# A change to a kernel

A Trainium2 kernel in raw Bass. Each change is traced through the code before it is run; then its result is given, and at the end why.

## The inputs

From the reference program:

~~~python
kernel_name = 'mk_seq_preln_d1_jaxref_r8_e2c8a8'
~~~

The reference program's inputs, by name, type and shape:

~~~text
L0_attn_x: float32 [8, 256, 128]
L0_attn_Wqkv: float32 [3072, 128]
L0_attn_bqkv: float32 [3072]
L0_attn_Wout: float32 [128, 1024]
L0_attn_bout: float32 [128]
L0_attn_rel_k_emb: float32 [129, 64]
L0_attn_rel_v_emb: float32 [129, 64]
L0_attn_alphas_raw: float32 [3, 16]
L0_ffn_base_w: float32 [128, 128]
L0_ffn_base_b: float32 [128]
L0_ffn_lora_A: float32 [128, 8]
L0_ffn_lora_B: float32 [8, 8, 128]
L0_ffn_router_w: float32 [8, 128]
L0_ffn_router_b: float32 [8]
~~~

## The kernel

This version passes the check below. Parts that the changes do not touch are left out, as marked.

~~~python
import numpy as np
import concourse.bass as bass
from concourse import mybir
from contextlib import ExitStack
def preln_attention_ffn(nc: bass.Bass, x_d, wqkv_d, bv_d, wout_d, bout_d, relk_d, relv_d, alphas_d,
                        wffn_d, bffn_d, lorab_d, out_d):
    f32, bf16 = mybir.dt.float32, mybir.dt.bfloat16
    ALU, ACT = mybir.AluOpType, mybir.ActivationFunctionType
    AX = mybir.AxisListType
    B, N, DIM = x_d.shape
    P = 128
    DH = relv_d.shape[1]
    VOCAB = relv_d.shape[0]
    MAXREL = (VOCAB - 1) // 2
    NP = wqkv_d.shape[0]
    H = 2 * NP
    ORDER = alphas_d.shape[1] // H
    TOPK = 32
    ROUNDS = TOPK // 8
    SCALE = DH ** -0.5
    E_ = 8
    R_ = lorab_d.shape[0] // E_
    SCALING = 16 / R_
    EPS = 1e-5
    T = N // P
    TILES = B * T
    HEADS = B * H
    BODY = 4
    ITS = HEADS // BODY
    LOW = -3.0e38
    WIN = 192
    EXT = 2 * P + MAXREL - 1
    EDGE0, EDGE1 = MAXREL - 1, P - 1
    FFN = DIM + E_ + R_
    LATE = P + 2 * ORDER
    xT_d = nc.dram_tensor("xT_scratch", (P, B * N), f32).ap()
    cols_d = nc.dram_tensor("cols_scratch", (P, NP * 4), f32).ap()
    late_d = nc.dram_tensor("late_scratch", (NP, LATE), f32).ap()
    band_d = [nc.dram_tensor(f"band_scratch{i}", (P, T * EXT), f32).ap() for i in range(BODY)]
    diag_d = [nc.dram_tensor(f"diag_scratch{i}", (P, T * 2 * P), f32).ap() for i in range(BODY)]
    ctx = ExitStack()
    with ctx:
        def sb(name, shape, dt=f32):
            return ctx.enter_context(nc.sbuf_tensor(name, shape, dt))
        def sem(name):
            return ctx.enter_context(nc.semaphore(name))
        ident = sb("ident", [P, P])
        ones = sb("ones", [P, P])
        tri0 = sb("tri0", [DH, DH])
        tri1 = sb("tri1", [P, P])
        relk = sb("relk", [P, VOCAB])
# ... lines 52 to 71 left out
        late = [sb(f"late{i}", [P, LATE]) for i in range(2)]
        q_sb = [sb(f"q_sb{i}", [P, N]) for i in range(2)]
        k_sb = [sb(f"k_sb{i}", [P, N + 2 * MAXREL]) for i in range(2)]
        v_sb = [sb(f"v_sb{i}", [P, T, P]) for i in range(2)]
        band = [sb(f"band{i}", [P, T * EXT]) for i in range(BODY)]
        skew = [sb(f"skew{i}", [P, T, WIN]) for i in range(BODY)]
# ... lines 78 to 83 left out
        a_sb = [sb(f"a_sb{i}", [P, T, N]) for i in range(BODY)]
        aT = [sb(f"aT{i}", [P, T, N]) for i in range(2)]
        diag = [sb(f"diag{i}", [P, T, P]) for i in range(BODY)]
        diagT = [sb(f"diagT{i}", [P, N]) for i in range(2)]
        tail0 = [sb(f"tail0_{i}", [DH, P]) for i in range(2)]
        tail1 = [sb(f"tail1_{i}", [P, P]) for i in range(2)]
        tailx = sb("tailx", [DH, DH])
        v1 = [sb(f"v1_{i}", [P, T, DH]) for i in range(2)]
        v2 = [sb(f"v2_{i}", [P, T, DH]) for i in range(2)]
        u1 = [sb(f"u1_{i}", [P, T, DH]) for i in range(2)]
        u2 = [sb(f"u2_{i}", [P, T, DH]) for i in range(2)]
        u3 = [sb(f"u3_{i}", [P, T, DH]) for i in range(2)]
# ... lines 96 to 116 left out
        def pb(name):
            return ctx.enter_context(nc.psum_tensor(name, [P, 512], f32))
        ps_s = [pb("ps_s0"), pb("ps_s1")]
        ps_t = [pb("ps_t0"), pb("ps_t1")]
        ps_qk, ps_p, ps_gv, ps_r = pb("ps_qk"), pb("ps_p"), pb("ps_gv"), pb("ps_r")
        ps_g, ps_v = ps_gv[:, 0:N], ps_gv[:, N:2 * N]
# ... lines 123 to 138 left out
        qk_ready, qk_saved = sem("qk_ready"), sem("qk_saved")
        v_ready, v_saved, v_biased = sem("v_ready"), sem("v_saved"), sem("v_biased")
        p_ready, band_saved, edges = sem("p_ready"), sem("band_saved"), sem("edges")
        band_out = [sem(f"band_out{i}") for i in range(BODY)]
        skew_in = [sem(f"skew_in{i}") for i in range(BODY)]
        s_ready = sem("s_ready")
# ... lines 145 to 147 left out
        normed = sem("normed")
        diag_out = [sem(f"diag_out{i}") for i in range(BODY)]
        diag_in = [sem(f"diag_in{i}") for i in range(BODY)]
        t_ready, t_saved = sem("t_ready"), sem("t_saved")
        g_ready, g_saved = sem("g_ready"), sem("g_saved")
        tails = sem("tails")
        r1_ready, r2_ready, r3_ready = sem("r1_ready"), sem("r2_ready"), sem("r3_ready")
        r1_saved, r2_saved, r3_saved = sem("r1_saved"), sem("r2_saved"), sem("r3_saved")
        u_done = sem("u_done")
# ... lines 157 to 171 left out
        def sweep(eng, slot):
            for it in (-1, 0, 1):
                for s in range(BODY):
                    slot(it, s)
            with eng.Fori(2, ITS - 2) as it:
                for s in range(BODY):
                    slot(it, s)
            for it in (ITS - 2, ITS - 1, ITS):
                for s in range(BODY):
                    slot(it, s)
        def there(it, s):
            return not isinstance(it, int) or 0 <= BODY * it + s < HEADS
        def wait(eng, semaphore, each, it, s):
            if not isinstance(it, int) or BODY * it + s >= 0:
                eng.wait_ge(semaphore, it * (BODY * each) + (s + 1) * each)
        def wait_pair(eng, semaphore, each, it, s):
            if not isinstance(it, int) or BODY * it + s >= 0:
                eng.wait_ge(semaphore, it * (2 * each) + (s // 2 + 1) * each)
        def wait_dma(eng, ring, it, s):
            if not isinstance(it, int) or BODY * it + s >= 0:
                eng.wait_ge(ring[s % BODY], it * 16 + (s // BODY + 1) * 16)
        def wait_pair_dma(eng, ring, each, it, s):
            if not isinstance(it, int) or BODY * it + s >= 0:
                p = s // 2
                eng.wait_ge(ring[p % 2], it * each + (p // 2 + 1) * each)
        def batches(eng, body):
            body(0)
            with eng.Fori(1, B) as b:
                body(b)
        def reach(eng, semaphore, value):
            if not isinstance(value, int) or value > 0:
                eng.wait_ge(semaphore, value)
        def settle(eng):
            eng.sem_inc(passed)
        CONSTS = 13
        @block.sync
        def _(sp):
            sp.dma_start(x_sb[:], x_d.rearrange("b (t p) d -> p (b t) d", p=P)).then_inc(x_in, 16)
            for dst, src in ((relk[0:DH, :], relk_d), (relk[DH:P, :], relk_d), (relv[:], relv_d[0:P, :]),
# ... lines 211 to 216 left out
                             (bffn[:], bffn_d.to_broadcast([P, DIM + E_])), (lorab[:], lorab_d)):
                sp.dma_start(dst, src).then_inc(consts_in, 16)
            sp.wait_ge(made, 6)
            for i in range(BODY):
                sp.dma_start(diag_d[i], zeros[:]).then_inc(scratch_zero, 16)
            sp.wait_ge(tables, 1)
            sp.dma_start(cols_d, colt[:].rearrange("p h c -> p (h c)")).then_inc(tables_out, 16)
# ... lines 224 to 229 left out
            def load_pair(it, s):
                par = (s // 2) % 2
                pair = it * 2 + s // 2
                hp, b = pair % NP, pair // NP
                wait_pair(sp, v_ready, 1, it, s - 4)
                settle(sp)
                wait_pair(sp, qk_saved, 4, it, s - 4)
                settle(sp)
                sp.dma_start(w_sb[par][:], wqkv_d[bass.ds(hp, 1), :, 0:3 * P].rearrange("h p c -> p (h c)")
                             ).then_inc(pair_in[par], 16)
                sp.dma_start(cols[par][:], cols_d[:, bass.ds(hp * 4, 4)]).then_inc(pair_in[par], 16)
                sp.dma_start(xT[par][:], xT_d[:, bass.ds(b * N, N)]).then_inc(pair_in[par], 16)
            def load_late(it, s):
                par = (s // 2) % 2
                hp = (it * 2 + s // 2) % NP
                wait_pair(sp, v_biased, 1, it, s - 4)
                settle(sp)
                wait(sp, u_done, 2, it, s - 3)
                settle(sp)
                sp.dma_start(late[par][:], late_d[bass.ds(hp, 1), :].to_broadcast([P, LATE])
                             ).then_inc(late_in[par], 16)
            load_pair(0, 0)
            def slot(it, s):
                if there(it, s - 1):
                    r = (s - 1) % BODY
                    wait(sp, normed, T, it, s - 1)
                    settle(sp)
                    wait_dma(sp, diag_in, it, s - 1 - BODY)
                    src = a_sb[r][:].rearrange("p t n -> p (t n)")
                    src = bass.AP(src.tensor, 0, [[T * N, P], [N + MAXREL, T], [1, WIN]])
                    dst = bass.AP(diag_d[r].tensor, MAXREL, [[T * 2 * P, P], [WIN, T], [1, WIN]])
                    sp.dma_start(dst, src).then_inc(diag_out[r], 16)
                if there(it, s + 2):
                    r = (s + 2) % BODY
                    wait_dma(sp, band_out, it, s + 2)
                    settle(sp)
                    wait(sp, s_ready, 1, it, s + 2 - BODY)
                    src = bass.AP(band_d[r].tensor, P - 1, [[T * EXT - 1, P], [EXT, T], [1, WIN]])
                    sp.dma_start(skew[r][:], src).then_inc(skew_in[r], 16)
                if there(it, s - 1):
                    r = (s - 1) % BODY
                    wait_dma(sp, diag_out, it, s - 1)
                    settle(sp)
                    wait(sp, g_ready, 1, it, s - 1 - BODY)
                    src = bass.AP(diag_d[r].tensor, 0, [[T * 2 * P + 1, P], [2 * P, T], [1, P]])
                    sp.dma_start(diag[r][:], src).then_inc(diag_in[r], 16)
                if s % 2 == 0 and there(it, s):
                    load_late(it, s)
                if there(it, s + 3):
                    r = (s + 3) % BODY
                    wait(sp, edges, 4, it, s + 3)
                    settle(sp)
                    wait_dma(sp, skew_in, it, s + 3 - BODY)
                    sp.dma_start(band_d[r], band[r][:]).then_inc(band_out[r], 16)
                if s % 2 == 0 and there(it, s + 6):
                    load_pair(it, s + 6)
            sweep(sp, slot)
            def send(b):
                for t in range(T):
                    reach(sp, o_done, b * T + (t + 1))
                    settle(sp)
                    sp.dma_start(out_d[bass.ds(b, 1), t * P:(t + 1) * P, :].rearrange("b p d -> p (b d)"),
                                 o_sb[t][:]).then_inc(out_sent[t], 16)
# ... lines 293 to 296 left out
        def _(pool):
            nc.gpsimd.memset(ones[:], 1.0).then_inc(made, 1)
            pool.wait_ge(made, 1)
            nc.gpsimd.affine_select(out=ident[:], in_=ones[:], compare_op=ALU.is_equal, fill=0.0, base=0,
                                    pattern=[[-1, P]], channel_multiplier=1).then_inc(made, 1)
# ... lines 302 to 305 left out
            for i in range(2):
                last = nc.gpsimd.memset(tail0[i][:], 0.0)
            last.then_inc(made, 1)
            nc.gpsimd.memset(zeros[:], 0.0).then_inc(made, 1)
            pool.wait_ge(x_in, 16)
            pool.wait_ge(consts_in, 16 * CONSTS)
            pool.wait_ge(made, 6)
            def slot(it, s):
                if there(it, s - 1):
                    r, par = (s - 1) % BODY, (s - 1) % 2
                    wait(pool, rinv_done, 1, it, s - 1)
                    settle(pool)
                    for t in range(T):
                        nc.gpsimd.tensor_scalar(a_sb[r][:, t, :], a_sb[r][:, t, :], rinv[par][:, t:t + 1], 1.0,
                                                ALU.mult, ALU.mult).then_inc(normed, 1)
                if there(it, s - 2):
                    par = s % 2
                    wait(pool, t_saved, 1, it, s - 2)
                    wait(pool, r1_ready, 1, it, s - 4)
                    wait(pool, tails, 4, it, s - 3)
                    nc.gpsimd.tensor_tensor(tail0[par][:, DH:P], aT[par][0:DH, 0, DH:P], tri0[:],
                                            ALU.mult).then_inc(tails, 1)
                    nc.gpsimd.tensor_tensor(tail1[par][:], aT[par][:, 0, P:2 * P], tri1[:],
                                            ALU.mult).then_inc(tails, 1)
                    nc.gpsimd.tensor_tensor(tailx[:], aT[par][0:DH, 1, P + DH:2 * P], tri0[:],
                                            ALU.mult).then_inc(tails, 1)
                    pool.wait_ge(tails, it * (4 * BODY) + (4 * (s - 2) + 3))
                    nc.gpsimd.tensor_tensor(tail1[par][0:DH, DH:P], tail1[par][0:DH, DH:P], tailx[:],
                                            ALU.add).then_inc(tails, 1)
                if there(it, s - 3):
                    par = (s - 3) % 2
                    wait(pool, u_done, 2, it, s - 3)
                    wait(pool, summed, 2, it, s - 4)
                    nc.gpsimd.tensor_tensor(u12[:], u1[par][:], u2[par][:], ALU.add).then_inc(summed, 1)
                    pool.wait_ge(summed, it * (2 * BODY) + (2 * (s - 3) + 1))
                    settle(pool)
                    nc.gpsimd.tensor_tensor(res[:, bass.ds(it * BODY + (s - 3), 1), :, :].rearrange("p k t d -> p (k t d)"),
                                            u12[:].rearrange("p t d -> p (t d)"),
                                            u3[par][:].rearrange("p t d -> p (t d)"), ALU.add).then_inc(summed, 1)
                if s % 2 == 1 and there(it, s - 1):
                    par = ((s - 1) // 2) % 2
                    wait_pair(pool, v_saved, 1, it, s - 1)
                    wait_pair_dma(pool, late_in, 16, it, s - 1)
                    nc.gpsimd.tensor_tensor(v_sb[par][:], v_sb[par][:],
                                            late[par][:, 0:P].unsqueeze(1).to_broadcast([P, T, P]),
                                            ALU.add).then_inc(v_biased, 1)
                if there(it, s + 3):
                    r = (s + 3) % BODY
                    wait(pool, band_saved, 1, it, s + 3)
                    settle(pool)
                    for t, left in ((0, EDGE0), (1, EDGE1)):
                        o, right = t * EXT, EXT - VOCAB - left
                        for a, n, c in ((o, left, o + left), (o + left + VOCAB, right, o + left + VOCAB - 1)):
                            nc.gpsimd.tensor_scalar(band[r][:, a:a + n], ones[:, 0:n], band[r][:, c:c + 1], 1.0,
                                                    ALU.mult, ALU.mult).then_inc(edges, 1)
            sweep(pool, slot)
            pool.wait_ge(xn_done, TILES)
            nc.gpsimd.tensor_tensor(x_sb[:], x_sb[:], bout[:].unsqueeze(1).to_broadcast([P, TILES, DIM]),
                                    ALU.add).then_inc(xb_done, 1)
            pool.wait_ge(summed, 2 * HEADS)
            def gather(b):
                for t in range(T):
                    reach(pool, rT_ready, (b - 1) * (2 * T) + (2 * t + 2))
                    nc.gpsimd.tensor_copy(rcur[t][:], res[:, bass.ds(b * H, H), t, :]).then_inc(rcur_done, 1)
            batches(pool, gather)
        @block.scalar
        def _(act):
            act.wait_ge(consts_in, 16 * CONSTS)
            nc.scalar.activation(late_sb[:, :, P:LATE], al_sb[:].rearrange("p (h c) -> p h c", h=NP), ACT.Exp,
                                 scale=-1.0).then_inc(alpha_exp, 1)
            act.wait_ge(dve_p, 2 * TILES + 1)
            nc.scalar.activation(std[:], mv[:, :, 1], ACT.Sqrt).then_inc(std_done, 1)
            for g in range(TILES // 4):
                act.wait_ge(xnT_ready, g + 1)
                nc.scalar.copy(xnT[:, g * 4 * P:(g + 1) * 4 * P], ps_s[g % 2][:]).then_inc(xnT_saved, 1)
            def slot(it, s):
                if there(it, s - 2):
                    par = s % 2
                    wait(act, g_ready, 1, it, s - 2)
                    wait(act, r1_ready, 1, it, s - 4)
                    nc.scalar.copy(diagT[par][:], ps_g).then_inc(g_saved, 1)
                if there(it, s):
                    par = s % 2
                    wait(act, nmax_done, 1, it, s)
                    wait(act, masked, T, it, s - 2)
                    for t in range(T):
                        nc.scalar.activation(e_sb[par][:, t, :], ps_s[par][:, t * N:(t + 1) * N], ACT.Exp,
                                             bias=nmax[par][:, t:t + 1], scale=1.0).then_inc(exp_done, 1)
                if there(it, s - 1):
                    par = (s - 1) % 2
                    wait(act, t_ready, 1, it, s - 1)
                    wait(act, r3_ready, 1, it, s - 3)
                    wait(act, tails, 4, it, s - 3)
                    nc.scalar.copy(aT[par][:].rearrange("p c n -> p (c n)"), ps_t[par][:]).then_inc(t_saved, 1)
                if there(it, s + 3):
                    r = (s + 3) % BODY
                    wait(act, p_ready, 1, it, s + 3)
                    wait_dma(act, band_out, it, s + 3 - BODY)
                    dst = bass.AP(band[r][:].tensor, EDGE0, [[T * EXT, P], [EXT + EDGE1 - EDGE0, T], [1, VOCAB]])
                    nc.scalar.copy(dst, ps_p[:, 0:T * VOCAB].rearrange("p (t c) -> p t c", t=T)).then_inc(band_saved, 1)
                def alpha(j):
                    c = P + (s % 2) * ORDER + j
                    return late[((s - 2) // 2) % 2][:, c:c + 1]
                flat = "p t d -> p (t d)"
                if there(it, s - 2):
                    par = s % 2
                    wait(act, r1_ready, 1, it, s - 2)
                    wait(act, summed, 2, it, s - 4)
                    if s % 2 == 0:
                        wait_pair_dma(act, late_in, 16, it, s - 2)
                    nc.scalar.copy(v1[par][:].rearrange(flat), ps_r[:, 0:P]).then_inc(r1_saved, 1)
                if s % 2 == 0 and there(it, s + 4):
                    par = (s // 2) % 2
                    wait_pair(act, qk_ready, 1, it, s + 4)
                    wait(act, s_ready, 1, it, s + 1)
                    c = cols[par]
                    nc.scalar.activation(q_sb[par][:], ps_qk[:, 0:N], ACT.Identity, bias=c[:, 0:1],
                                         scale=1.0).then_inc(qk_saved, 1)
                    for a, n, src, col in ((0, MAXREL, 0, 2), (MAXREL, N, 0, 1), (MAXREL + N, MAXREL, N - MAXREL, 3)):
                        nc.scalar.activation(k_sb[par][:, a:a + n], ps_qk[:, N + src:N + src + n], ACT.Identity,
                                             bias=c[:, col:col + 1], scale=SCALE).then_inc(qk_saved, 1)
                if there(it, s - 2):
                    par = s % 2
                    wait(act, r2_ready, 1, it, s - 2)
                    nc.scalar.copy(v2[par][:].rearrange(flat), ps_r[:, P:2 * P]).then_inc(r2_saved, 1)
                    wait(act, r1_saved, 1, it, s - 2)
                    nc.scalar.activation(u1[par][:].rearrange(flat), v1[par][:].rearrange(flat), ACT.Copy,
                                         scale=alpha(0)).then_inc(u_done, 1)
                if s % 2 == 1 and there(it, s + 1):
                    par = ((s + 1) // 2) % 2
                    wait_pair(act, v_ready, 1, it, s + 1)
                    wait(act, r1_ready, 1, it, s - 2)
                    nc.scalar.copy(v_sb[par][:].rearrange("p t d -> p (t d)"), ps_v).then_inc(v_saved, 1)
                if there(it, s - 2):
                    par = s % 2
                    wait(act, r3_ready, 1, it, s - 2)
                    nc.scalar.activation(u3[par][:].rearrange(flat), ps_r[:, 2 * P:3 * P], ACT.Copy,
                                         scale=alpha(2)).then_inc(r3_saved, 1)
                    wait(act, r2_saved, 1, it, s - 2)
                    nc.scalar.activation(u2[par][:].rearrange(flat), v2[par][:].rearrange(flat), ACT.Copy,
                                         scale=alpha(1)).then_inc(u_done, 1)
            sweep(act, slot)
            def save_res(b):
                for t in range(T):
                    for half in range(2):
                        reach(act, y_ready, (b - 1) * T + (t + 1))
                        act.wait_ge(rT_ready, b * (2 * T) + (2 * t + half + 1))
                        nc.scalar.copy(rT[t][:, half * NP // 2:(half + 1) * NP // 2, :].rearrange("p h n -> p (h n)"),
                                       ps_s[half][:]).then_inc(rT_saved, 1)
# ... lines 455 to 457 left out
            def second(b):
                for t in range(T):
                    act.wait_ge(ynT_ready, b * T + (t + 1))
                    nc.scalar.copy(ynT[t][:], ps_t[t][:, 0:P]).then_inc(ynT_saved, 1)
                    act.wait_ge(lmax_done, b * T + (t + 1))
                    nc.scalar.activation(gate[t][:], base[t][:, DIM:DIM + E_], ACT.Exp, bias=lmax[t][:, 0:1],
                                         scale=1.0, accum_out=gsum[t][:, 0:1]).then_inc(gate_exp, 1)
                    act.wait_ge(zT_ready, b * T + (t + 1))
                    nc.scalar.mul(zT[t][:], ps_t[t][0:E_ * R_, P:2 * P], SCALING).then_inc(zT_saved, 1)
            batches(act, second)
        @block.vector
        def _(dve):
            steps = [0]
            def own(ins):
                steps[0] += 1
                ins.then_inc(dve_p, 1)
                dve.wait_ge(dve_p, steps[0])
# ... lines 475 to 493 left out
            for t in range(T):
                last = nc.vector.memset(z_sb[t][:], 0.0)
            last.then_inc(tables, 1)
            dve.wait_ge(std_done, 1)
            own(nc.vector.reciprocal(rstd[:], std[:]))
# ... lines 499 to 501 left out
            STEPS = T * (2 * ROUNDS - 1)
            def slot(it, s):
                if not there(it, s):
                    return
                par, r = s % 2, s % BODY
                m = top8[par]
                def own_step(i):
                    dve.wait_ge(top_step, i + 1)
                wait(dve, s_ready, 1, it, s)
                settle(dve)
                if there(it, s - 1):
                    dve.wait_ge(top_step, STEPS)
                    dve.sem_clear(top_step)
                step = 0
                for n in range(ROUNDS):
                    for t in range(T):
                        src = ps_s[par][:, t * N:(t + 1) * N] if n == 0 else work[t][:, (n - 1) % 2, :]
                        if n:
                            own_step(step - T)
                        nc.vector.max(m[:, t, 8 * n:8 * n + 8], src).then_inc(top_step, 1)
                        step += 1
                    if n < ROUNDS - 1:
                        for t in range(T):
                            src = ps_s[par][:, t * N:(t + 1) * N] if n == 0 else work[t][:, (n - 1) % 2, :]
                            own_step(step - T)
                            nc.vector.match_replace(work[t][:, n % 2, :], m[:, t, 8 * n:8 * n + 8], src,
                                                    LOW).then_inc(top_step, 1)
                            step += 1
                    if n == 0:
                        wait(dve, exp_done, T, it, s - 2)
                        nc.vector.tensor_scalar(nmax[par][:], m[:, :, 0], -1.0, None, ALU.mult).then_inc(nmax_done, 1)
                wait(dve, exp_done, T, it, s)
                wait(dve, t_ready, 1, it, s - BODY)
                wait_dma(dve, diag_out, it, s - BODY)
                wait(dve, normed, T, it, s - 2)
                for t in range(T):
                    own_step(step - T + t)
                    nc.vector.scalar_tensor_tensor(a_sb[r][:, t, :], ps_s[par][:, t * N:(t + 1) * N],
                                                   m[:, t, TOPK - 1:TOPK], e_sb[par][:, t, :], ALU.is_ge, ALU.mult,
                                                   accum_out=rsum[par][:, t:t + 1]).then_inc(masked, 1)
                wait(dve, masked, T, it, s)
                nc.vector.reciprocal(rinv[par][:], rsum[par][:]).then_inc(rinv_done, 1)
# ... lines 544 to 546 left out
            def add_attention(b):
                for t in range(T):
# ... lines 549 to 559 left out
                    settle(dve)
                    nc.vector.tensor_copy(mv[:, bass.ds(i, 1), :].rearrange("p i d -> p (i d)"), agg[t][:]).then_inc(dve_p, 1)
                    dve.wait_ge(dve_p, b * (3 * T) + (base_steps + 3 * t + 3))
            batches(dve, add_attention)
            nc.vector.tensor_scalar(mv[:, :, 1], mv[:, :, 1], EPS, None, ALU.add).then_inc(y_stats, 1)
            dve.wait_ge(std2_done, 1)
            base2 = base_steps + 3 * TILES
            nc.vector.reciprocal(rstd[:], std[:]).then_inc(dve_p, 1)
            dve.wait_ge(dve_p, base2 + 1)
            def second(b):
                for t in range(T):
# ... lines 571 to 573 left out
                    nc.vector.tensor_scalar(yn[t][:], y, mv[:, bass.ds(i, 1), 0:1].rearrange("p i d -> p (i d)"),
                                            rstd[:, bass.ds(i, 1)], ALU.subtract, ALU.mult).then_inc(yn_done, 1)
                    dve.wait_ge(f_ready, b * T + (t + 1))
                    nc.vector.tensor_tensor(base[t][:, 0:DIM + E_], ps_f[t][:, 0:DIM + E_], bffn[:],
                                            ALU.add).then_inc(dve_p, 1)
                    nc.vector.tensor_copy(base[t][:, DIM + E_:FFN], ps_f[t][:, DIM + E_:FFN]).then_inc(dve_p, 1)
                    dve.wait_ge(dve_p, b * (3 * T) + (k0 + 2))
                    nc.vector.tensor_reduce(lmax[t][:], base[t][:, DIM:DIM + E_], AX.X, ALU.max, negate=True).then_inc(lmax_done, 1)
                    dve.wait_ge(gate_exp, b * T + (t + 1))
                    nc.vector.reciprocal(gsum[t][:, 1:2], gsum[t][:, 0:1]).then_inc(dve_p, 1)
                    dve.wait_ge(dve_p, b * (3 * T) + (k0 + 3))
                    nc.vector.tensor_scalar(gbf[t][:], gate[t][:], gsum[t][:, 1:2], None, ALU.mult).then_inc(f_saved, 1)
                    dve.wait_ge(f_saved, b * T + (t + 1))
                    nc.vector.tensor_tensor(z_sb[t][:, 0:E_ * R_].rearrange("p (e r) -> p e r", e=E_), gbf[t][:].unsqueeze(2).to_broadcast([P, E_, R_]),
                                            base[t][:, DIM + E_:FFN].unsqueeze(1).to_broadcast([P, E_, R_]),
                                            ALU.mult).then_inc(z_done, 1)
                    dve.wait_ge(l_ready, b * T + (t + 1))
                    nc.vector.tensor_tensor(base[t][:, 0:DIM], base[t][:, 0:DIM], y, ALU.add).then_inc(y_done, 1)
                    dve.wait_ge(y_done, b * T + (TILES + t + 1))
                    reach(dve, out_sent[t], b * 16)
                    nc.vector.tensor_tensor(o_sb[t][:], ps_y[t][:, 0:P], base[t][:, 0:DIM],
                                            ALU.add).then_inc(o_done, 1)
            batches(dve, second)
        @block.tensor
        def _(pe):
            mm, transpose = nc.tensor.matmul, nc.tensor.transpose
            pe.wait_ge(made, 6)
            for g in range(TILES // 4):
# ... lines 602 to 604 left out
                for i in range(4):
                    last = transpose(ps_s[g % 2][:, i * P:(i + 1) * P], xn[:, 4 * g + i, :], ident[:])
                last.then_inc(xnT_ready, 1)
            pe.wait_ge(xnT_saved, TILES // 4)
            pe.wait_ge(tables, 1)
            def slot(it, s):
                if there(it, s + 1):
                    j = s + 1
                    par, r, pair, h = j % 2, j % BODY, (j // 2) % 2, (j % 2) * DH
                    wait_dma(pe, skew_in, it, j)
                    wait(pe, masked, T, it, j - 2)
                    q, k, d = q_sb[pair], k_sb[pair], skew[r]
                    far = (MAXREL + N, 0)
                    near = (MAXREL, 2 * MAXREL)
                    for t in range(T):
# ... lines 620 to 624 left out
                        last = mm(ps_s[par][:, f:f + N - WIN], lhsT, k[h:h + DH, far[t]:far[t] + N - WIN],
                                  start=True, stop=True)
                    last.then_inc(s_ready, 1)
                if there(it, s - 2):
                    r = (s - 2) % BODY
                    wait_dma(pe, diag_in, it, s - 2)
                    wait(pe, g_saved, 1, it, s - 3)
                    if s % 2 == 0 and there(it, s):
                        wait_pair(pe, v_saved, 1, it, s)
                    for t in range(T):
                        last = transpose(ps_g[:, t * P:(t + 1) * P], diag[r][:, t, :], ident[:])
                    last.then_inc(g_ready, 1)
                if there(it, s - 1):
                    r, par = (s - 1) % BODY, (s - 1) % 2
                    wait(pe, normed, T, it, s - 1)
                    wait(pe, t_saved, 1, it, s - 3)
                    for c in range(T):
                        for t in range(T):
                            last = transpose(ps_t[par][:, c * N + t * P:c * N + (t + 1) * P],
                                             a_sb[r][:, t, c * P:(c + 1) * P], ident[:])
                    last.then_inc(t_ready, 1)
                if there(it, s + 3):
                    j = s + 3
                    pair, h = (j // 2) % 2, (j % 2) * DH
                    wait_pair(pe, qk_saved, 4, it, j)
                    wait(pe, band_saved, 1, it, j - 1)
                    for t in range(T):
                        last = mm(ps_p[:, t * VOCAB:(t + 1) * VOCAB], q_sb[pair][h:h + DH, t * P:(t + 1) * P],
                                  relk[h:h + DH, :], start=True, stop=True)
                    last.then_inc(p_ready, 1)
                def power(src, col, ready):
                    for t in range(T):
                        for c in range(T):
                            last = mm(ps_r[:, col + t * DH:col + (t + 1) * DH], aT[par][:, c, t * P:(t + 1) * P],
                                      src[:, c, :], start=(c == 0), stop=(c == T - 1))
                    last.then_inc(ready, 1)
                par = s % 2
                if there(it, s - 2):
                    j = s - 2
                    pair, h = (j // 2) % 2, (j % 2) * DH
                    wait(pe, t_saved, 1, it, j)
                    wait(pe, g_saved, 1, it, j)
                    wait(pe, tails, 4, it, j)
                    wait_pair(pe, v_biased, 1, it, j)
                    wait(pe, r3_saved, 1, it, j - 1)
                    for t in range(T):
                        out = ps_r[:, t * DH:(t + 1) * DH]
# ... lines 672 to 677 left out
                        else:
                            last = mm(out, tail1[par][:], tailv[:], start=False, stop=True)
                    last.then_inc(r1_ready, 1)
                if s % 2 == 0 and there(it, s + 4):
                    pair = (s // 2) % 2
                    wait_pair_dma(pe, pair_in, 48, it, s + 4)
                    wait_pair(pe, qk_saved, 4, it, s + 2)
                    mm(ps_qk[:, 0:N], w_sb[pair][:, 0:P], xT[pair][:], start=True, stop=True)
                    mm(ps_qk[:, N:2 * N], w_sb[pair][:, P:2 * P], xT[pair][:], start=True,
                       stop=True).then_inc(qk_ready, 1)
                if there(it, s - 2):
                    wait(pe, r1_saved, 1, it, s - 2)
                    power(v1[par], P, r2_ready)
                if s % 2 == 0 and there(it, s + 2):
                    pair = ((s + 2) // 2) % 2
                    wait_pair(pe, v_saved, 1, it, s)
                    wait(pe, g_saved, 1, it, s - 2)
                    for c in range(T):
                        last = mm(ps_v[:, c * P:(c + 1) * P], xT[pair][:, c * P:(c + 1) * P],
                                  w_sb[pair][:, 2 * P:3 * P], start=True, stop=True)
                    last.then_inc(v_ready, 1)
                if there(it, s - 2):
                    wait(pe, r2_saved, 1, it, s - 2)
                    power(v2[par], 2 * P, r3_ready)
            sweep(pe, slot)
            pe.wait_ge(r3_saved, HEADS)
            pe.wait_ge(masked, T * HEADS)
            def project(b):
                for t in range(T):
                    pe.wait_ge(rcur_done, b * T + (t + 1))
                    for half in range(2):
                        reach(pe, rT_saved, b * (2 * T) + (2 * t + half - 1))
                        for i in range(NP // 2):
                            h = half * NP // 2 + i
                            last = transpose(ps_s[half][:, i * P:(i + 1) * P],
                                             rcur[t][:, 2 * h:2 * h + 2, :].rearrange("p a d -> p (a d)"), ident[:])
                        last.then_inc(rT_ready, 1)
                    pe.wait_ge(rT_saved, b * (2 * T) + (2 * t + 2))
                    reach(pe, y_done, (b - 1) * T + (t + 1))
                    for h in range(NP):
                        last = mm(ps_y[t][:, 0:P], rT[t][:, h, :], wout[:, h, :],
                                  start=(h == 0), stop=(h == NP - 1))
                    last.then_inc(y_ready, 1)
            batches(pe, project)
            pe.wait_ge(y_done, TILES)
            def second(b):
                for t in range(T):
                    pe.wait_ge(yn_done, b * T + (t + 1))
                    transpose(ps_t[t][:, 0:P], yn[t][:], ident[:]).then_inc(ynT_ready, 1)
                    pe.wait_ge(ynT_saved, b * T + (t + 1))
                    mm(ps_f[t][:, 0:FFN], ynT[t][:], wffn[:], start=True, stop=True).then_inc(f_ready, 1)
                    pe.wait_ge(z_done, b * T + (t + 1))
                    transpose(ps_t[t][:, P:2 * P], z_sb[t][:], ident[:]).then_inc(zT_ready, 1)
                    pe.wait_ge(zT_saved, b * T + (t + 1))
                    mm(ps_y[t][:, 0:P], zT[t][:], lorab[:], start=True, stop=True).then_inc(l_ready, 1)
            batches(pe, second)
def kernel(L0_attn_x, L0_attn_Wqkv, L0_attn_bqkv, L0_attn_Wout, L0_attn_bout, L0_attn_rel_k_emb,
# ... lines 735 to 740 left out
        relk=L0_attn_rel_k_emb, relv=L0_attn_rel_v_emb, alphas=L0_attn_alphas_raw, bw=L0_ffn_base_w,
# ... lines 742 to 761 left out
    for name, a in ins.items():
        a = np.ascontiguousarray(a)
        arrays[f"in_{name}"] = a
        args.append(nc.dram_tensor(f"in_{name}", a.shape, mybir.dt.from_np(a.dtype), kind="ExternalInput").ap())
    args.append(nc.dram_tensor("out_0", f["x"].shape, mybir.dt.float32, kind="ExternalOutput").ap())
# ... lines 767 to 770 left out
~~~

## The check

Each version is built for the chip and then run in the instruction-level simulator with its race detector on. The run must end, and the outputs must be finite and agree with the reference within bounds. A version can fail by a data race, a semaphore race, a deadlock, NaN or inf, wrong values, a read of memory that it has not written, or a refusal by the build. The simulator fills memory that was never written with NaN and refuses most reads of bytes that still belong to an earlier tile. The race detector takes semaphore waits and drains, with what follows from them, as order. Queue order serves between TensorE's matmuls and transposes, except in the row-tile case below; on another engine it does not order a compute instruction's write after an earlier compute instruction's read, whatever the distance. It also counts as data races, when nothing orders them, two engines on one PSUM bank and 32-partition quadrant, reads included; two matmuls from different row tiles of one tiling mode into one bank and quadrant; and two Pool instructions in which different Q7 cores both read or both write the same 16 partitions, the cores being counted from each operand's start partition. A wait on an engine's compute instruction covers its earlier compute instructions. Most reads of SBUF or PSUM bytes last written under another tensor's name are refused, padding included.

## Change 1, to the kernel above

~~~diff
--- before.py
+++ after.py
@@ -259,20 +259,6 @@
                     src = bass.AP(src.tensor, 0, [[T * N, P], [N + MAXREL, T], [1, WIN]])
                     dst = bass.AP(diag_d[r].tensor, MAXREL, [[T * 2 * P, P], [WIN, T], [1, WIN]])
                     sp.dma_start(dst, src).then_inc(diag_out[r], 16)
-                if there(it, s + 2):
-                    r = (s + 2) % BODY
-                    wait_dma(sp, band_out, it, s + 2)
-                    settle(sp)
-                    wait(sp, s_ready, 1, it, s + 2 - BODY)
-                    src = bass.AP(band_d[r].tensor, P - 1, [[T * EXT - 1, P], [EXT, T], [1, WIN]])
-                    sp.dma_start(skew[r][:], src).then_inc(skew_in[r], 16)
-                if there(it, s - 1):
-                    r = (s - 1) % BODY
-                    wait_dma(sp, diag_out, it, s - 1)
-                    settle(sp)
-                    wait(sp, g_ready, 1, it, s - 1 - BODY)
-                    src = bass.AP(diag_d[r].tensor, 0, [[T * 2 * P + 1, P], [2 * P, T], [1, P]])
-                    sp.dma_start(diag[r][:], src).then_inc(diag_in[r], 16)
                 if s % 2 == 0 and there(it, s):
                     load_late(it, s)
                 if there(it, s + 3):
@@ -281,6 +267,20 @@
                     settle(sp)
                     wait_dma(sp, skew_in, it, s + 3 - BODY)
                     sp.dma_start(band_d[r], band[r][:]).then_inc(band_out[r], 16)
+                if there(it, s - 1):
+                    r = (s - 1) % BODY
+                    wait_dma(sp, diag_out, it, s - 1)
+                    settle(sp)
+                    wait(sp, g_ready, 1, it, s - 1 - BODY)
+                    src = bass.AP(diag_d[r].tensor, 0, [[T * 2 * P + 1, P], [2 * P, T], [1, P]])
+                    sp.dma_start(diag[r][:], src).then_inc(diag_in[r], 16)
+                if there(it, s + 3):
+                    r = (s + 3) % BODY
+                    wait_dma(sp, band_out, it, s + 3)
+                    settle(sp)
+                    wait(sp, s_ready, 1, it, s + 3 - BODY)
+                    src = bass.AP(band_d[r].tensor, P - 1, [[T * EXT - 1, P], [EXT, T], [1, WIN]])
+                    sp.dma_start(skew[r][:], src).then_inc(skew_in[r], 16)
                 if s % 2 == 0 and there(it, s + 6):
                     load_pair(it, s + 6)
             sweep(sp, slot)
@@ -318,20 +318,15 @@
                     for t in range(T):
                         nc.gpsimd.tensor_scalar(a_sb[r][:, t, :], a_sb[r][:, t, :], rinv[par][:, t:t + 1], 1.0,
                                                 ALU.mult, ALU.mult).then_inc(normed, 1)
-                if there(it, s - 2):
-                    par = s % 2
-                    wait(pool, t_saved, 1, it, s - 2)
-                    wait(pool, r1_ready, 1, it, s - 4)
-                    wait(pool, tails, 4, it, s - 3)
-                    nc.gpsimd.tensor_tensor(tail0[par][:, DH:P], aT[par][0:DH, 0, DH:P], tri0[:],
-                                            ALU.mult).then_inc(tails, 1)
-                    nc.gpsimd.tensor_tensor(tail1[par][:], aT[par][:, 0, P:2 * P], tri1[:],
-                                            ALU.mult).then_inc(tails, 1)
-                    nc.gpsimd.tensor_tensor(tailx[:], aT[par][0:DH, 1, P + DH:2 * P], tri0[:],
-                                            ALU.mult).then_inc(tails, 1)
-                    pool.wait_ge(tails, it * (4 * BODY) + (4 * (s - 2) + 3))
-                    nc.gpsimd.tensor_tensor(tail1[par][0:DH, DH:P], tail1[par][0:DH, DH:P], tailx[:],
-                                            ALU.add).then_inc(tails, 1)
+                if there(it, s + 3):
+                    r = (s + 3) % BODY
+                    wait(pool, band_saved, 1, it, s + 3)
+                    settle(pool)
+                    for t, left in ((0, EDGE0), (1, EDGE1)):
+                        o, right = t * EXT, EXT - VOCAB - left
+                        for a, n, c in ((o, left, o + left), (o + left + VOCAB, right, o + left + VOCAB - 1)):
+                            nc.gpsimd.tensor_scalar(band[r][:, a:a + n], ones[:, 0:n], band[r][:, c:c + 1], 1.0,
+                                                    ALU.mult, ALU.mult).then_inc(edges, 1)
                 if there(it, s - 3):
                     par = (s - 3) % 2
                     wait(pool, u_done, 2, it, s - 3)
@@ -349,15 +344,20 @@
                     nc.gpsimd.tensor_tensor(v_sb[par][:], v_sb[par][:],
                                             late[par][:, 0:P].unsqueeze(1).to_broadcast([P, T, P]),
                                             ALU.add).then_inc(v_biased, 1)
-                if there(it, s + 3):
-                    r = (s + 3) % BODY
-                    wait(pool, band_saved, 1, it, s + 3)
-                    settle(pool)
-                    for t, left in ((0, EDGE0), (1, EDGE1)):
-                        o, right = t * EXT, EXT - VOCAB - left
-                        for a, n, c in ((o, left, o + left), (o + left + VOCAB, right, o + left + VOCAB - 1)):
-                            nc.gpsimd.tensor_scalar(band[r][:, a:a + n], ones[:, 0:n], band[r][:, c:c + 1], 1.0,
-                                                    ALU.mult, ALU.mult).then_inc(edges, 1)
+                if there(it, s - 1):
+                    par = (s - 1) % 2
+                    wait(pool, t_saved, 1, it, s - 1)
+                    wait(pool, r1_ready, 1, it, s - 3)
+                    wait(pool, tails, 4, it, s - 2)
+                    nc.gpsimd.tensor_tensor(tail0[par][:, DH:P], aT[par][0:DH, 0, DH:P], tri0[:],
+                                            ALU.mult).then_inc(tails, 1)
+                    nc.gpsimd.tensor_tensor(tail1[par][:], aT[par][:, 0, P:2 * P], tri1[:],
+                                            ALU.mult).then_inc(tails, 1)
+                    nc.gpsimd.tensor_tensor(tailx[:], aT[par][0:DH, 1, P + DH:2 * P], tri0[:],
+                                            ALU.mult).then_inc(tails, 1)
+                    pool.wait_ge(tails, it * (4 * BODY) + (4 * (s - 1) + 3))
+                    nc.gpsimd.tensor_tensor(tail1[par][0:DH, DH:P], tail1[par][0:DH, DH:P], tailx[:],
+                                            ALU.add).then_inc(tails, 1)
             sweep(pool, slot)
             pool.wait_ge(xn_done, TILES)
             nc.gpsimd.tensor_tensor(x_sb[:], x_sb[:], bout[:].unsqueeze(1).to_broadcast([P, TILES, DIM]),
@@ -379,11 +379,21 @@
                 act.wait_ge(xnT_ready, g + 1)
                 nc.scalar.copy(xnT[:, g * 4 * P:(g + 1) * 4 * P], ps_s[g % 2][:]).then_inc(xnT_saved, 1)
             def slot(it, s):
+                def alpha(j):
+                    c = P + (s % 2) * ORDER + j
+                    return late[((s - 2) // 2) % 2][:, c:c + 1]
+                flat = "p t d -> p (t d)"
                 if there(it, s - 2):
                     par = s % 2
                     wait(act, g_ready, 1, it, s - 2)
                     wait(act, r1_ready, 1, it, s - 4)
                     nc.scalar.copy(diagT[par][:], ps_g).then_inc(g_saved, 1)
+                if there(it, s + 3):
+                    r = (s + 3) % BODY
+                    wait(act, p_ready, 1, it, s + 3)
+                    wait_dma(act, band_out, it, s + 3 - BODY)
+                    dst = bass.AP(band[r][:].tensor, EDGE0, [[T * EXT, P], [EXT + EDGE1 - EDGE0, T], [1, VOCAB]])
+                    nc.scalar.copy(dst, ps_p[:, 0:T * VOCAB].rearrange("p (t c) -> p t c", t=T)).then_inc(band_saved, 1)
                 if there(it, s):
                     par = s % 2
                     wait(act, nmax_done, 1, it, s)
@@ -391,22 +401,6 @@
                     for t in range(T):
                         nc.scalar.activation(e_sb[par][:, t, :], ps_s[par][:, t * N:(t + 1) * N], ACT.Exp,
                                              bias=nmax[par][:, t:t + 1], scale=1.0).then_inc(exp_done, 1)
-                if there(it, s - 1):
-                    par = (s - 1) % 2
-                    wait(act, t_ready, 1, it, s - 1)
-                    wait(act, r3_ready, 1, it, s - 3)
-                    wait(act, tails, 4, it, s - 3)
-                    nc.scalar.copy(aT[par][:].rearrange("p c n -> p (c n)"), ps_t[par][:]).then_inc(t_saved, 1)
-                if there(it, s + 3):
-                    r = (s + 3) % BODY
-                    wait(act, p_ready, 1, it, s + 3)
-                    wait_dma(act, band_out, it, s + 3 - BODY)
-                    dst = bass.AP(band[r][:].tensor, EDGE0, [[T * EXT, P], [EXT + EDGE1 - EDGE0, T], [1, VOCAB]])
-                    nc.scalar.copy(dst, ps_p[:, 0:T * VOCAB].rearrange("p (t c) -> p t c", t=T)).then_inc(band_saved, 1)
-                def alpha(j):
-                    c = P + (s % 2) * ORDER + j
-                    return late[((s - 2) // 2) % 2][:, c:c + 1]
-                flat = "p t d -> p (t d)"
                 if there(it, s - 2):
                     par = s % 2
                     wait(act, r1_ready, 1, it, s - 2)
@@ -414,6 +408,16 @@
                     if s % 2 == 0:
                         wait_pair_dma(act, late_in, 16, it, s - 2)
                     nc.scalar.copy(v1[par][:].rearrange(flat), ps_r[:, 0:P]).then_inc(r1_saved, 1)
+                if there(it, s - 1):
+                    par = (s - 1) % 2
+                    wait(act, t_ready, 1, it, s - 1)
+                    wait(act, r3_ready, 1, it, s - 3)
+                    wait(act, tails, 4, it, s - 3)
+                    nc.scalar.copy(aT[par][:].rearrange("p c n -> p (c n)"), ps_t[par][:]).then_inc(t_saved, 1)
+                if there(it, s - 2):
+                    par = s % 2
+                    wait(act, r2_ready, 1, it, s - 2)
+                    nc.scalar.copy(v2[par][:].rearrange(flat), ps_r[:, P:2 * P]).then_inc(r2_saved, 1)
                 if s % 2 == 0 and there(it, s + 4):
                     par = (s // 2) % 2
                     wait_pair(act, qk_ready, 1, it, s + 4)
@@ -426,24 +430,20 @@
                                              bias=c[:, col:col + 1], scale=SCALE).then_inc(qk_saved, 1)
                 if there(it, s - 2):
                     par = s % 2
-                    wait(act, r2_ready, 1, it, s - 2)
-                    nc.scalar.copy(v2[par][:].rearrange(flat), ps_r[:, P:2 * P]).then_inc(r2_saved, 1)
+                    wait(act, r3_ready, 1, it, s - 2)
+                    nc.scalar.activation(u3[par][:].rearrange(flat), ps_r[:, 2 * P:3 * P], ACT.Copy,
+                                         scale=alpha(2)).then_inc(r3_saved, 1)
                     wait(act, r1_saved, 1, it, s - 2)
                     nc.scalar.activation(u1[par][:].rearrange(flat), v1[par][:].rearrange(flat), ACT.Copy,
                                          scale=alpha(0)).then_inc(u_done, 1)
+                    wait(act, r2_saved, 1, it, s - 2)
+                    nc.scalar.activation(u2[par][:].rearrange(flat), v2[par][:].rearrange(flat), ACT.Copy,
+                                         scale=alpha(1)).then_inc(u_done, 1)
                 if s % 2 == 1 and there(it, s + 1):
                     par = ((s + 1) // 2) % 2
                     wait_pair(act, v_ready, 1, it, s + 1)
                     wait(act, r1_ready, 1, it, s - 2)
                     nc.scalar.copy(v_sb[par][:].rearrange("p t d -> p (t d)"), ps_v).then_inc(v_saved, 1)
-                if there(it, s - 2):
-                    par = s % 2
-                    wait(act, r3_ready, 1, it, s - 2)
-                    nc.scalar.activation(u3[par][:].rearrange(flat), ps_r[:, 2 * P:3 * P], ACT.Copy,
-                                         scale=alpha(2)).then_inc(r3_saved, 1)
-                    wait(act, r2_saved, 1, it, s - 2)
-                    nc.scalar.activation(u2[par][:].rearrange(flat), v2[par][:].rearrange(flat), ACT.Copy,
-                                         scale=alpha(1)).then_inc(u_done, 1)
             sweep(act, slot)
             def save_res(b):
                 for t in range(T):
@@ -608,6 +608,31 @@
             pe.wait_ge(xnT_saved, TILES // 4)
             pe.wait_ge(tables, 1)
             def slot(it, s):
+                def power(src, col, ready):
+                    par = s % 2
+                    for t in range(T):
+                        for c in range(T):
+                            last = mm(ps_r[:, col + t * DH:col + (t + 1) * DH], aT[par][:, c, t * P:(t + 1) * P],
+                                      src[:, c, :], start=(c == 0), stop=(c == T - 1))
+                    last.then_inc(ready, 1)
+                if there(it, s - 2):
+                    r = (s - 2) % BODY
+                    wait_dma(pe, diag_in, it, s - 2)
+                    wait(pe, g_saved, 1, it, s - 3)
+                    if s % 2 == 0 and there(it, s):
+                        wait_pair(pe, v_saved, 1, it, s)
+                    for t in range(T):
+                        last = transpose(ps_g[:, t * P:(t + 1) * P], diag[r][:, t, :], ident[:])
+                    last.then_inc(g_ready, 1)
+                if there(it, s + 3):
+                    j = s + 3
+                    pair, h = (j // 2) % 2, (j % 2) * DH
+                    wait_pair(pe, qk_saved, 4, it, j)
+                    wait(pe, band_saved, 1, it, j - 1)
+                    for t in range(T):
+                        last = mm(ps_p[:, t * VOCAB:(t + 1) * VOCAB], q_sb[pair][h:h + DH, t * P:(t + 1) * P],
+                                  relk[h:h + DH, :], start=True, stop=True)
+                    last.then_inc(p_ready, 1)
                 if there(it, s + 1):
                     j = s + 1
                     par, r, pair, h = j % 2, j % BODY, (j // 2) % 2, (j % 2) * DH
@@ -626,42 +651,8 @@
                                   start=True, stop=True)
                     last.then_inc(s_ready, 1)
                 if there(it, s - 2):
-                    r = (s - 2) % BODY
-                    wait_dma(pe, diag_in, it, s - 2)
-                    wait(pe, g_saved, 1, it, s - 3)
-                    if s % 2 == 0 and there(it, s):
-                        wait_pair(pe, v_saved, 1, it, s)
-                    for t in range(T):
-                        last = transpose(ps_g[:, t * P:(t + 1) * P], diag[r][:, t, :], ident[:])
-                    last.then_inc(g_ready, 1)
-                if there(it, s - 1):
-                    r, par = (s - 1) % BODY, (s - 1) % 2
-                    wait(pe, normed, T, it, s - 1)
-                    wait(pe, t_saved, 1, it, s - 3)
-                    for c in range(T):
-                        for t in range(T):
-                            last = transpose(ps_t[par][:, c * N + t * P:c * N + (t + 1) * P],
-                                             a_sb[r][:, t, c * P:(c + 1) * P], ident[:])
-                    last.then_inc(t_ready, 1)
-                if there(it, s + 3):
-                    j = s + 3
-                    pair, h = (j // 2) % 2, (j % 2) * DH
-                    wait_pair(pe, qk_saved, 4, it, j)
-                    wait(pe, band_saved, 1, it, j - 1)
-                    for t in range(T):
-                        last = mm(ps_p[:, t * VOCAB:(t + 1) * VOCAB], q_sb[pair][h:h + DH, t * P:(t + 1) * P],
-                                  relk[h:h + DH, :], start=True, stop=True)
-                    last.then_inc(p_ready, 1)
-                def power(src, col, ready):
-                    for t in range(T):
-                        for c in range(T):
-                            last = mm(ps_r[:, col + t * DH:col + (t + 1) * DH], aT[par][:, c, t * P:(t + 1) * P],
-                                      src[:, c, :], start=(c == 0), stop=(c == T - 1))
-                    last.then_inc(ready, 1)
-                par = s % 2
-                if there(it, s - 2):
                     j = s - 2
-                    pair, h = (j // 2) % 2, (j % 2) * DH
+                    par, pair, h = j % 2, (j // 2) % 2, (j % 2) * DH
                     wait(pe, t_saved, 1, it, j)
                     wait(pe, g_saved, 1, it, j)
                     wait(pe, tails, 4, it, j)
@@ -678,6 +669,18 @@
                         else:
                             last = mm(out, tail1[par][:], tailv[:], start=False, stop=True)
                     last.then_inc(r1_ready, 1)
+                if there(it, s - 1):
+                    r, par = (s - 1) % BODY, (s - 1) % 2
+                    wait(pe, normed, T, it, s - 1)
+                    wait(pe, t_saved, 1, it, s - 3)
+                    for c in range(T):
+                        for t in range(T):
+                            last = transpose(ps_t[par][:, c * N + t * P:c * N + (t + 1) * P],
+                                             a_sb[r][:, t, c * P:(c + 1) * P], ident[:])
+                    last.then_inc(t_ready, 1)
+                if there(it, s - 2):
+                    wait(pe, r1_saved, 1, it, s - 2)
+                    power(v1[s % 2], P, r2_ready)
                 if s % 2 == 0 and there(it, s + 4):
                     pair = (s // 2) % 2
                     wait_pair_dma(pe, pair_in, 48, it, s + 4)
@@ -686,8 +689,8 @@
                     mm(ps_qk[:, N:2 * N], w_sb[pair][:, P:2 * P], xT[pair][:], start=True,
                        stop=True).then_inc(qk_ready, 1)
                 if there(it, s - 2):
-                    wait(pe, r1_saved, 1, it, s - 2)
-                    power(v1[par], P, r2_ready)
+                    wait(pe, r2_saved, 1, it, s - 2)
+                    power(v2[s % 2], 2 * P, r3_ready)
                 if s % 2 == 0 and there(it, s + 2):
                     pair = ((s + 2) // 2) % 2
                     wait_pair(pe, v_saved, 1, it, s)
@@ -696,9 +699,6 @@
                         last = mm(ps_v[:, c * P:(c + 1) * P], xT[pair][:, c * P:(c + 1) * P],
                                   w_sb[pair][:, 2 * P:3 * P], start=True, stop=True)
                     last.then_inc(v_ready, 1)
-                if there(it, s - 2):
-                    wait(pe, r2_saved, 1, it, s - 2)
-                    power(v2[par], 2 * P, r3_ready)
             sweep(pe, slot)
             pe.wait_ge(r3_saved, HEADS)
             pe.wait_ge(masked, T * HEADS)
~~~

### Trace

1. Hunks in order, with g = BODY*it + s.
 - SP: the `skew_in` DMA moves from head g+2 to g+3 and goes last but one. The `diag_in` DMA now follows `load_late` and the `band_out` DMA. Touches `band_d`, `skew`, `diag_d`, `diag`.
 - Pool: `edges` moves to second place. `tails` moves last and from head g-2 to g-1. Touches `band`, `aT`, `tail0`, `tail1`, `tailx`.
 - ACT: order becomes diagT, band, exp(g), v1, aT(g-1), v2, q/k, u3/u1/u2, v_sb. Touches banks ps_g/ps_v, ps_p, ps_s, ps_r, ps_t, ps_qk.
 - PE: order becomes g(g-2), p(g+3), s(g+1), r1(g-2), t(g-1), r2, qk(g+4), r3, v(g+2). `par` becomes local.
 No shapes or allocations change.

2. Python names. `power` sets its own `par = s % 2`, and its callers use `v1[s % 2]` and `v2[s % 2]`. The r1 block sets `par, pair, h = j % 2, ...`; since j = s-2, the parity equals s%2. ACT sets `par = s % 2` again after the q/k block, and `alpha` depends only on s. Part of r1 and part of the s block are left out; the names they could take from these blocks are still set. This closes.

3. Skew one head earlier. Is `skew[r]` still being read? Head g+3 shares r with g-1. The read of head g-1 is PE's s block, and SP holds `wait(sp, s_ready, 1, it, s + 3 - BODY)`. At g=5 this is head 8 against head 4: value it*4+(s+3-4+1) = 4+1 = 5, which is heads 0..4. Correct. The DRAM read of `band_d[r]` follows `wait_dma(sp, band_out, it, s + 3)`, which asks for the full 16 of that ring. The Trainium skill's page on DMA says the full increment means landed data, whereas placing both DMAs on the same queue is not a substitute for that wait. The next `band_d[r]` write waits on `skew_in` of head g-1.

4. Tails one head earlier. For head j=g-1 the internal wait is `4*(s-1)+3` plus 16*it: at it=0,s=1 it is 3; at it=1,s=0 it is 15 = 4*3+3; at it=2,s=3 it is 43 = 4*10+3. All match 4j+3. `aT[par]` is complete by `t_saved` of g-1. `tail0/1[par]` were last read by r1(g-3), covered by `r1_ready` s-3. `tailx` was last read by the add of g-2, covered by `tails` at s-2. Does ACT overwrite `aT` under Pool's read? ACT's aT(g-1) waits `tails` and `r3_ready` of g-3, the previous owner of that parity. Pool operands all start at partition 0, so each core keeps its own partitions.

5. Band. ACT writes `band[r]` for g+3 after `band_out` of g-1. Pool edges follow `band_saved`; SP's DMA follows four `edges` per head. ps_p: PE's p(g+3) waits `band_saved` of g+2, so neither the ACT read nor the other row tile's p matmul overlaps it.

6. ps_r is one bank. r1(g-2) waits `r3_saved` of g-3; r2 waits `r1_saved`; r3 waits `r2_saved`. ACT's reads each wait their ready semaphore. PE's t(g-1) between r1 and r2 writes ps_t, another bank, after `t_saved` of g-3.

7. ps_gv holds ps_g and ps_v. In even slot g, v(g+2) waits `g_saved` of g-2. ACT reads ps_v in slot g+1 after copying diagT for g-1, so PE's transpose there has completed. PE's next transpose, in even slot g+2, waits `v_saved` of that pair. In the final trip `there(it, s)` is false from HEADS on, but the last pair's save was awaited at slot HEADS-2. No overlap.

8. ACT write after own read. v1 for head g-2 overwrites what u1(g-4) read; ACT order alone would not serve. `wait(act, summed, 2, it, s - 4)` stands before v1, and Pool's sum waited `u_done` twice per head, so u1 and u2 reads are over. The same wait covers v2, u1, u2 and u3. u3 now precedes both u increments, so Pool's `u_done` wait covers it. `load_late` waits `u_done` 2*(g-2), covering alpha reads of g-3.

9. ps_s and DVE. exp(g) waits `nmax_done`, after DVE's first-round ps_s reads, and DVE returns only after `exp_done`. s(g+1) waits `masked` of g-1. q/k overwrite waits `s_ready` of g+1, and p(g+1) was issued two slots earlier. `a_sb`, `m`, `rinv` and `rsum` keep their waits in printed code.

10. Deadlock, steady slot g. SP: normed(g-1) comes from Pool's first block, which needs DVE and ACT slot g-1. `edges` g+3 needs Pool block 2, ACT block 2 and PE block 2; those need g_ready(g-2), hence diag_in(g-2) from SP slot g-1, not slot g. So putting the diag DMA after the band DMA closes no cycle. PE's s(g+1) needs skew from SP slot g-2. `load_late` needs ACT slot g-1 and Pool slot g-3.

11. The tight PE/ACT pair: PE r1 → ACT v1; PE t → ACT aT; PE r2 after ACT v1; ACT v2 after PE r2; PE qk → ACT q/k; PE r3 after ACT v2, which precedes q/k; ACT u3 last. PE r1 needs tails(g-2) and v_biased from Pool slot g-1. That tails block needs aT(g-2) from ACT slot g-1. `load_pair(g+6)` needs v_ready(g+2), PE slot g's last block, which needs nothing of SP slot g beyond earlier slots: pair_in(g+4) is from SP slot g-2. Everything points backwards.

12. First trips. Slot -4: PE computes qk for pair 0 from `load_pair(0, 0)`, and ACT saves it (s_ready(-3) skipped). Slot -3: p(0), band(0), edges(0), band DMA, then skew(0). Slot -2: v for pair 0, releasing `load_pair` of head 4. Slot -1: v saved, s(0) with skew(0) landed. Last trip: tails(HEADS-1) at slot HEADS, r1..r3 at HEADS+1 after tails, sum at HEADS+2. PE leaves only after `r3_saved` HEADS, ACT's last PSUM read in the sweep.

13. Semaphores: each moved counter keeps a single incrementing engine and per-head order. A ring is incremented again only after its former count was awaited, so no wait can be met by a foreign increment.

14. Weighing: no fault found. The riskiest new access is Pool's tails for g-1 in the same slot as the ACT copy of aT. `wait(pool, t_saved, 1, it, s - 1)` with `r1_ready` at s-3 closes it, and the skew prefetch is closed by `s_ready` of g-1. The forecast is a pass, with residual doubt in the left-out lines.

Verdict before the run: it passes the check (chance of passing: 90 in 100).

### Result

The version passed the check.

## Why change 1 passed

A near version read memory that it had not written, or went out of bounds:

~~~text
RuntimeError: Attempt to read data for sbuf tensor aT1 (id: 67) accessed memory that's uninitialized
~~~

From that version to this one:

~~~diff
--- before.py
+++ after.py
@@ -610,4 +610,5 @@
             def slot(it, s):
                 def power(src, col, ready):
+                    par = s % 2
                     for t in range(T):
                         for c in range(T):
@@ -615,5 +616,4 @@
                                       src[:, c, :], start=(c == 0), stop=(c == T - 1))
                     last.then_inc(ready, 1)
-                par = s % 2
                 if there(it, s - 2):
                     r = (s - 2) % BODY
@@ -653,5 +653,5 @@
                 if there(it, s - 2):
                     j = s - 2
-                    pair, h = (j // 2) % 2, (j % 2) * DH
+                    par, pair, h = j % 2, (j // 2) % 2, (j % 2) * DH
                     wait(pe, t_saved, 1, it, j)
                     wait(pe, g_saved, 1, it, j)
@@ -681,5 +681,5 @@
                 if there(it, s - 2):
                     wait(pe, r1_saved, 1, it, s - 2)
-                    power(v1[par], P, r2_ready)
+                    power(v1[s % 2], P, r2_ready)
                 if s % 2 == 0 and there(it, s + 4):
                     pair = (s // 2) % 2
@@ -691,5 +691,5 @@
                 if there(it, s - 2):
                     wait(pe, r2_saved, 1, it, s - 2)
-                    power(v2[par], 2 * P, r3_ready)
+                    power(v2[s % 2], 2 * P, r3_ready)
                 if s % 2 == 0 and there(it, s + 2):
                     pair = ((s + 2) // 2) % 2
~~~

In the new order PE's `s(g+1)` block stands just ahead of the `r1` block, and the `t(g-1)` block between `r1` and the `power` calls; in the near version no assignment of `par = s % 2` stands between them and those uses. Both set `par` to the opposite parity of the head `r1` and `power` serve. The code rule that decides is Python scope: a local, also one read through a closure, holds its last assignment.

The passing version sets `par` anew: `par, pair, h = j % 2, ...` in `r1`, `par = s % 2` inside `power`, and `v1[s % 2]`, `v2[s % 2]`.

The near version assigned `par = s % 2` once, before the blocks. At it=0, s=2 (head 0) the `s` block sets `par = 3 % 2 = 1`, and `r1` does not reset it. ACT's copy into `aT[1]` is for head 1; in that slot it follows the v1 copy, which waits `r1_ready` of head 0. `aT1` is therefore still unwritten, as the message says, while `t_saved` of head 0 covers only `aT[0]`. The first read is likely in `r1`'s left-out matmuls; the message names no instruction. `power` would also go wrong, since the `t` block leaves `par = 1` in that slot.

In the kernel before the change, `par = s % 2` stood after the `s` and `t` blocks and before both uses, which protected them.

On a chip. No chip run of this version is shown, and a pass in the simulator leaves that open.

The trace in hindsight. The forecast was right. Step 2 decided it: it found the `par` assignments in `power` and `r1`, and j = s-2 gives s%2. The recounts agree: `s_ready` 5 at g=5, tails waits 3, 15 and 43, `u_done` 2*(g-2). Step 2 rests partly on left-out lines of `r1` and the `s` block; the run settles that doubt for the simulator. Step 14 named Pool's tails as the riskiest access, but the near version's run points to the parity name in PE's reordered blocks. The waits that steps 3 to 13 rely on also stand in the near version and did not protect it, since they guard head 0's buffer, not the one it indexed.

To carry over. When blocks of a slot function are reordered, trace each plain name such as `par`, closures included, to its last assignment before every use, and check that the buffer it selects is the one the block's waits cover.
